# A change to a kernel

A Trainium2 kernel in raw Bass. Each change is traced through the code before it is run; then its result is given, and at the end why.

## The inputs

From the reference program:

~~~python
kernel_name = 'mk_prb_d1_jaxref_r8_938b06'
~~~

The reference program's inputs, by name, type and shape:

~~~text
L0_attn_x: float32 [16, 256, 128]
L0_attn_ln1_w: float32 [128]
L0_attn_ln1_b: float32 [128]
L0_attn_Wqk: float32 [32, 128]
L0_attn_bqk: float32 [32]
L0_attn_Wv: float32 [256, 128]
L0_attn_bv: float32 [256]
L0_attn_Wg: float32 [256, 128]
L0_attn_bg: float32 [256]
L0_attn_Wo: float32 [128, 256]
L0_attn_bo: float32 [128]
L0_attn_ln2_w: float32 [128]
L0_attn_ln2_b: float32 [128]
L0_attn_gamma: float32 [4, 32]
L0_attn_beta: float32 [4, 32]
L0_attn_pos_emb: float32 [65]
L0_ffn_W_r: float32 [128, 128]
L0_ffn_W_k: float32 [128, 128]
L0_ffn_W_v: float32 [128, 128]
L0_ffn_mu_r: float32 [128]
L0_ffn_mu_k: float32 [128]
~~~

## The kernel

This version passes the check below. Parts that the changes do not touch are left out, as marked.

~~~python
from contextlib import ExitStack
import concourse.bass as bass
from concourse import mybir
ALU = mybir.AluOpType
ACT = mybir.ActivationFunctionType
AXIS = mybir.AxisListType
F32 = mybir.dt.float32
BF16 = mybir.dt.bfloat16
F32R = mybir.dt.float32r
P = 128
SEQ = 256
D = 128
QK = 32
E = 256
EC = E // P
GROUP = 64
HG = P // GROUP
UNIT = 512
NB = UNIT // SEQ
NT = UNIT // P
NG = UNIT // GROUP
NX = 4
BLOCK = 32
HT = NT // 2
MAX_REL = 32
WARM = 13
EPS = 1e-5
W_QK, W_V, W_G, W_O, W_R, W_K, W_F = 0, 64, 320, 576, 832, 960, 1088
W_ALL = 1216
V_LN1W, V_LN1B, V_MUR, V_MUK, V_BG, V_BQK, V_HEADS = 0, 1, 2, 3, 4, 6, 7
V_ALL = 11
R_BV, R_BO, R_LN2W, R_LN2B = 0, 256, 384, 512
R_POS = R_ALL = 640
C_ID, C_ROPE, C_HEADEYE = 0, 128, 384
C_FLIP = C_ALL = 416
def block_kernel(nc, x, weights, vectors, rows, consts, out):
    tokens = x.shape[0] * x.shape[1]
    units = tokens // UNIT
    final = units - 1
    assert x.shape[1] == SEQ and tokens % UNIT == 0 and units >= NX
    x_units = x.rearrange("(u b) (t p) d -> u p (b t) d", b=NB, p=P)
    out_units = out.rearrange("(u b) (t p) d -> u p (b t) d", b=NB, p=P)
    ratio_rows = nc.dram_tensor("ratio_rows", (2, UNIT), F32, kind="Internal").ap()
    with ExitStack() as ctx:
        def sb(name, shape, dt=F32):
            return ctx.enter_context(nc.sbuf_tensor(name, shape, dt))
        def sem(name):
            return ctx.enter_context(nc.semaphore(name))
# ... lines 49 to 51 left out
        row = sb("row", [P, R_ALL])
# ... lines 53 to 63 left out
        wo = sb("wo", [P, EC, D])
        wo_sum = sb("wo_sum", [P, EC])
        bo_sum = sb("bo_sum", [P, 1])
        bo = sb("bo", [P, D])
        X = [sb(f"X{b}", [P, NT, D]) for b in range(NX)]
        st = sb("st", [P, NT, 6])
        mv = [sb(f"mv{p}", [P, NT, 2]) for p in range(2)]
        var = [sb(f"var{p}", [P, 2, NT]) for p in range(2)]
        rstd = [sb(f"rstd{p}", [P, 2, NT]) for p in range(2)]
        q_half = sb("q_half", [P, NT])
        q = sb("q", [P, BLOCK])
        qT = [sb(f"qT{p}", [P, BLOCK]) for p in range(2)]
        Q = [sb(f"Q{p}", [P, UNIT]) for p in range(2)]
        minus = [sb(f"minus{p}", [P, NT]) for p in range(2)]
        minus0 = sb("first_minus", [P, NT])
        shift = sb("shift", [P, NT])
        xa = sb("xa", [P, NT, D])
        xhi = sb("xhi", [P, UNIT], F32R)
        xlo = sb("xlo", [P, UNIT], F32R)
        shift0 = sb("first_shift", [P, NT])
        xn0 = sb("xn0", [P, NT, D])
        xnT = sb("xnT", [P, NB, SEQ + 1])
        step = sb("step", [P, NB, SEQ])
        xr = sb("xr", [P, NB, SEQ])
        xk = sb("xk", [P, NB, SEQ])
        kr = sb("kr", [P, UNIT])
        kact = sb("kact", [P, UNIT])
        rt = sb("rt", [P, UNIT])
        ffn = sb("ffn", [P, UNIT])
        xb = sb("xb", [P, NT, D])
        rest = sb("rest", [P, UNIT])
        s = sb("s", [2 * QK, UNIT])
        Z = sb("Z", [P, NB, SEQ])
        qb = sb("qb", [P, UNIT])
        kb = sb("kb", [P, UNIT])
        lk = sb("lk", [P, NT, QK])
        v = sb("v", [P, NT, E])
        g = [sb(f"g{p}", [P, EC, UNIT]) for p in range(2)]
        a1 = sb("a1", [P, NT, GROUP])
        a2 = sb("a2", [P, NT, P])
        kvs = sb("kvs", [3 * QK, NB, E], F32R)
        lqs = sb("lqs", [3 * QK, UNIT], F32R)
        gated = sb("gated", [P, EC, UNIT])
        squared = sb("squared", [P, D])
        power = sb("power", [P, NT])
        st2 = sb("st2", [P, NT, 6])
        mv2 = sb("mv2", [P, NT, 2])
        var3 = sb("var3", [P, NT])
        rstd3 = sb("rstd3", [P, NT])
        Y = [sb(f"Y{p}", [P, NT, D]) for p in range(2)]
        ps = ctx.enter_context(nc.psum_tensor("ps", [P, 8, 512], F32))
        ln2w, ln2b = row[:, R_LN2W:R_LN2W + D], row[:, R_LN2B:R_LN2B + D]
        ident = cst[:, C_ID:C_ID + P]
        rope = cst[:, C_ROPE:C_ROPE + SEQ]
        p_att = p_v = ps[:, 0:2, :]
        p_kv = p_heads = ps[:, 2, :]
        p_g = ps[:, 3:5, :]
        p_k = ps[:, 4, :]
        p_r = p_ffn = ps[:, 5, :]
        p_o = ps[:, 6, :]
        p_scores = p_qk = ps[:, 7, :]
        p_column, p_row = ps[:, 7, 0:EC + 1], ps[:, 2, E:2 * E]
        p_last = [ps[:, b, 0:D] for b in (3, 4, 6, 2)]
        def p_xa(n):
            return ps[:, (5, 6)[n] if n < 2 else 3, :]
        w_loaded, vec_loaded, cst_loaded = sem("w_loaded"), sem("vec_loaded"), sem("cst_loaded")
        row_loaded, w_rest_loaded, rope_loaded = sem("row_loaded"), sem("w_rest_loaded"), sem("rope_loaded")
        flip_loaded, bias_loaded = sem("flip_loaded"), sem("bias_loaded")
        ident_loaded, bv_loaded = sem("ident_loaded"), sem("bv_loaded")
        first_loaded = [sem(f"first_loaded{h}") for h in range(2)]
        x_loaded = [sem(f"x_loaded{b}") for b in range(NX)]
        q_stored = sem("q_stored")
        q_loaded = [sem(f"q_loaded{p}") for p in range(2)]
        lq_copied = sem("lq_copied")
        y_stored = [sem(f"y_stored{p}") for p in range(2)]
        setup_pool, idle_ready, heads_built = sem("setup_pool"), sem("idle_ready"), sem("heads_built")
        ln1b_ready, wf_ready, bo_ready = sem("ln1b_ready"), sem("wf_ready"), sem("bo_ready")
        minus0_ready, shift0_ready = sem("minus0_ready"), sem("shift0_ready")
        w_split, pbias_done, pbias_ready = sem("w_split"), sem("pbias_done"), sem("pbias_ready")
        row_done, row_ready = sem("row_done"), sem("row_ready")
        sums_ready, means_ready, wo_ready = sem("sums_ready"), sem("means_ready"), sem("wo_ready")
        vbias_ready, obias_ready, marks_set = sem("vbias_ready"), sem("obias_ready"), sem("marks_set")
        first_var_ready, first_rstd_ready = sem("first_var_ready"), sem("first_rstd_ready")
        stats_ready, aggr_ready, var_ready = sem("stats_ready"), sem("aggr_ready"), sem("var_ready")
        rstd_ready, q_half_ready = sem("rstd_ready"), sem("q_half_ready")
        q_ready, qT_ready = sem("q_ready"), sem("qT_ready")
        minus_ready, shift_ready = sem("minus_ready"), sem("shift_ready")
        xn_ready, xnT_done = sem("xn_ready"), sem("xnT_done")
        xa_ready, xaT_done = sem("xa_ready"), sem("xaT_done")
        xhi_ready, xlo_ready, xnT_ready = sem("xhi_ready"), sem("xlo_ready"), sem("xnT_ready")
        step_ready, mix_ready = sem("step_ready"), sem("mix_ready")
        qk_done, s_ready, Z_ready = sem("qk_done"), sem("s_ready"), sem("Z_ready")
        heads_done = sem("heads_done")
        heads_ready, lk_ready = sem("heads_ready"), sem("lk_ready")
        g_done, g_ready, v_done, v_ready = sem("g_done"), sem("g_ready"), sem("v_done"), sem("v_ready")
        scores_done, a1_ready, a2_ready = sem("scores_done"), sem("a1_ready"), sem("a2_ready")
        k_done, kr_ready, kact_ready = sem("k_done"), sem("kr_ready"), sem("kact_ready")
        r_done, rt_ready = sem("r_done"), sem("rt_ready")
        ffnv_done, ffn_ready = sem("ffnv_done"), sem("ffn_ready")
        xb_ready, rest_ready = sem("xb_ready"), sem("rest_ready")
        kv_done, kvh_ready, kv_ready = sem("kv_done"), sem("kvh_ready"), sem("kv_ready")
        kv_copied, last_kv_copied = sem("kv_copied"), sem("last_kv_copied")
        lq_ready = sem("lq_ready")
        att_done, gated_ready, o_done = sem("att_done"), sem("gated_ready"), sem("o_done")
        power_ready, last_rest_ready = sem("power_ready"), sem("last_rest_ready")
        stats3_ready, aggr3_ready, var3_ready, rstd3_ready, o1_ready, y_ready = (
            sem("stats3_ready"), sem("aggr3_ready"), sem("var3_ready"), sem("rstd3_ready"),
            sem("o1_ready"), sem("y_ready"))
        def gate_order(n):
            return range(EC) if n == 0 else range(EC - 1, -1, -1)
        def wait_input(eng, n):
            if n == 0:
                for h in range(2):
                    eng.wait_ge(first_loaded[h], 16)
            else:
                eng.wait_ge(x_loaded[n % NX], 16 * (n // NX if n % NX == 0 else n // NX + 1))
        def store_tile(eng, t):
            eng.wait_ge(y_ready, NT * final + t + 1)
            eng.dma_start(out_units[final][:, t:t + 1, :], Y[final % 2][:, t:t + 1, :]
                          ).then_inc(y_stored[final % 2], 16)
        block = ctx.enter_context(nc.Block())
        @block.sync
        def _(sp):
            def load(n):
                if n >= NX:
                    sp.wait_ge(xa_ready, NT * (n - NX + 1))
                    sp.wait_ge(xb_ready, n - NX + 1)
                sp.dma_start(X[n % NX][:], x_units[n]).then_inc(x_loaded[n % NX], 16)
            def store_ratio(n):
                sp.wait_ge(qT_ready, n)
                if n >= 3:
                    sp.wait_ge(q_loaded[n % 2], 16 * ((n - 1) // 2))
                blocks = ratio_rows[n % 2].rearrange("(t b j) -> b t j", t=NT, j=BLOCK)
                for b in range(P // BLOCK):
                    sp.dma_start(blocks[b], qT[n % 2][b * BLOCK:b * BLOCK + NT, :]).then_inc(q_stored, 16)
            def spread_ratio(n):
                sp.wait_ge(q_stored, 16 * (P // BLOCK) * n)
                if n >= 3:
                    sp.wait_ge(xnT_ready, n - 1)
                sp.dma_start(Q[n % 2][:], ratio_rows[n % 2:n % 2 + 1, :].to_broadcast([P, UNIT])
                             ).then_inc(q_loaded[n % 2], 16)
            def copy_kv(u):
                sp.wait_ge(kvh_ready, NB * EC * (u + 1))
                sp.dma_start(kvs[QK:2 * QK, :, :].bitcast(F32), kvs[0:QK, :, :].bitcast(F32)
                             ).then_inc(kv_copied, 16)
            def store(n):
                sp.wait_ge(y_ready, NT * (n + 1))
                sp.dma_start(out_units[n], Y[n % 2][:]).then_inc(y_stored[n % 2], 16)
# ... lines 212 to 215 left out
            sp.dma_start(Z[2 * QK:P, :, :], lower.unsqueeze(1).to_broadcast([P - 2 * QK, NB, SEQ])
                         ).then_inc(rope_loaded, 16)
            flip = consts[0:GROUP, C_FLIP:C_FLIP + GROUP]
            sp.dma_start(kb[GROUP:P, :].rearrange("p (c j) -> p c j", c=NG),
                         flip.unsqueeze(1).to_broadcast([GROUP, NG, GROUP])).then_inc(flip_loaded, 16)
            skewed = bass.AP(rows.tensor, R_POS, [[1, GROUP], [0, NG], [1, GROUP]])
            sp.dma_start(qb[GROUP:P, :].rearrange("p (c i) -> p c i", c=NG), skewed
                         ).then_inc(bias_loaded, 16)
            sp.dma_start(w[:, W_O:W_ALL], weights[:, W_O:W_ALL]).then_inc(w_rest_loaded, 16)
# ... lines 225 to 227 left out
            spread_ratio(1)
            for u in range(units):
                if u < final:
                    copy_kv(u)
                if u:
                    store(u - 1)
                if u == 0:
                    store_ratio(2)
                    spread_ratio(2)
                if u and u + 2 < units:
                    store_ratio(u + 2)
                    spread_ratio(u + 2)
                if u + NX < units:
                    load(u + NX)
            for t in range(0, NT, 2):
                store_tile(sp, t)
            for p in range(2):
                stores = (units + 1 - p) // 2 + (NT - 1 if p == final % 2 else 0)
                sp.wait_ge(y_stored[p], 16 * stores)
        @block.gpsimd
        def _(pool):
# ... lines 249 to 251 left out
            for b in range(NB):
                pool.memset(xnT[:, b, 0:1], 0.0).then_inc(setup_pool, 1)
            pool.memset(a2[:], 0.0).then_inc(setup_pool, 1)
            pool.memset(kb[0:QK, :], 0.0).then_inc(setup_pool, 1)
            pool.memset(q[:], 0.0).then_inc(setup_pool, 1)
            pool.wait_ge(idle_ready, 1)
            pool.wait_ge(setup_pool, 5 + NB)
            def rstds(n):
                pool.wait_ge(var_ready, 2 * (n + 1))
                if n >= 3:
                    pool.wait_ge(q_ready, n - 2)
                if n >= 2:
                    pool.wait_ge(xa_ready, NT * (n - 1))
                    pool.wait_ge(xn_ready, NT)
                pool.tensor_tensor(rstd[n % 2][:], var[n % 2][:], mhalf[:], ALU.pow).then_inc(rstd_ready, 1)
            def shifts(n):
                pool.wait_ge(rstd_ready, n + 1)
                if n >= 3:
                    pool.wait_ge(xa_ready, NT * n)
                pool.wait_ge(minus_ready, n - 1)
                pool.tensor_tensor(shift[:], minus[n % 2][:], rstd[n % 2][:, 1, :], ALU.mult
                                   ).then_inc(shift_ready, 1)
            def half_ratios(n):
                pool.wait_ge(rstd_ready, n + 1)
                if n >= 2:
                    pool.wait_ge(q_ready, n - 1)
                pool.tensor_tensor(q_half[:], rstd[n % 2][:, 0, :], var[n % 2][:, 1, :], ALU.mult
                                   ).then_inc(q_half_ready, 1)
            def ratios(n):
                pool.wait_ge(q_half_ready, n)
                if n >= 2:
                    pool.wait_ge(qT_ready, n - 1)
                pool.tensor_tensor(q[:, 0:NT], q_half[:], rstd[n % 2][:, 1, :], ALU.mult
                                   ).then_inc(q_ready, 1)
            def steps(n):
                pool.wait_ge(xnT_ready, n + 1)
                if n:
                    pool.wait_ge(mix_ready, 2 * n)
                pool.tensor_tensor(step[:], xnT[:, :, 1:SEQ + 1], xnT[:, :, 0:SEQ],
                                   ALU.subtract).then_inc(step_ready, 1)
            def rotary_inputs(n):
                pool.wait_ge(s_ready, n + 1)
                if n:
                    pool.wait_ge(heads_done, n)
                pool.tensor_tensor(Z[0:2 * QK, :, :], s[:].rearrange("p (b n) -> p b n", b=NB),
                                   rope[0:2 * QK, :].unsqueeze(1).to_broadcast([2 * QK, NB, SEQ]),
                                   ALU.mult).then_inc(Z_ready, 1)
            def low_queries(n, before, count):
                pool.wait_ge(before, count)
                pool.wait_ge(heads_ready, 3 * (n + 1))
                if n:
                    pool.wait_ge(att_done, EC * n)
                pool.tensor_tensor(lqs[QK:2 * QK, :], qb[0:QK, :], lqs[0:QK, :].bitcast(F32),
                                   ALU.subtract).then_inc(lq_ready, 1)
                pool.wait_ge(lq_ready, n + 1)
            def residuals(u):
                pool.wait_ge(row_loaded, 16)
                wait_input(pool, u)
                if u:
                    pool.wait_ge(rest_ready, u)
                pool.tensor_tensor(xb[:], X[u % NX][:], ln2b.unsqueeze(1).to_broadcast([P, NT, D]),
                                   ALU.add).then_inc(xb_ready, 1)
            def squares(u):
                pool.wait_ge(kr_ready, u + 1)
                if u:
                    pool.wait_ge(ffnv_done, u)
                pool.tensor_tensor(kact[:], kr[:], kr[:], ALU.mult).then_inc(kact_ready, 1)
            def rests(u):
                pool.wait_ge(ffn_ready, u + 1)
                pool.wait_ge(xb_ready, u + 1)
                if u:
                    pool.wait_ge(y_ready, NT * u)
                pool.tensor_tensor(rest[:], ffn[:], xb[:].rearrange("p t d -> p (t d)"),
                                   ALU.add).then_inc(rest_ready, 1)
            def rstd3s(u):
                pool.wait_ge(var3_ready, u + 1)
                if u:
                    pool.wait_ge(y_ready, NT * u)
                pool.tensor_tensor(rstd3[:], var3[:], mhalf[:, 0, :], ALU.pow).then_inc(rstd3_ready, 1)
            for h in range(2):
                half = slice(h * HT, (h + 1) * HT)
                pool.wait_ge(first_var_ready, h + 1)
                pool.tensor_tensor(rstd[0][:, 1, half], var[0][:, 1, half], mhalf[:, 1, half], ALU.pow
                                   ).then_inc(first_rstd_ready, 1)
            pool.wait_ge(var_ready, 2)
            pool.tensor_tensor(rstd[0][:, 0, :], var[0][:, 0, :], mhalf[:, 0, :], ALU.pow
                               ).then_inc(rstd_ready, 1)
            pool.wait_ge(rstd_ready, 1)
            pool.wait_ge(minus0_ready, 1)
            pool.tensor_tensor(shift0[:], minus0[:], rstd[0][:, 0, :], ALU.mult).then_inc(shift0_ready, 1)
            pool.wait_ge(cst_loaded, 16)
            pool.wait_ge(vec_loaded, 16)
            for h in range(4):
                pool.tensor_scalar(heads[:, h * QK:(h + 1) * QK], cst[:, C_HEADEYE:C_HEADEYE + QK],
                                   vec[:, V_HEADS + h:V_HEADS + h + 1], None, ALU.mult
                                   ).then_inc(heads_built, 1)
            rstds(1)
            half_ratios(1)
            ratios(1)
            pool.wait_ge(qT_ready, 1)
            steps(0)
            pool.wait_ge(xa_ready, 2 * NT)
            low_queries(0, step_ready, 1)
            pool.wait_ge(sums_ready, 2)
            pool.tensor_scalar(wo_sum[:], wo_sum[:], -1.0 / D, None, ALU.mult).then_inc(means_ready, 1)
            pool.tensor_scalar(bo_sum[:], bo_sum[:], -1.0 / D, None, ALU.mult).then_inc(means_ready, 1)
            residuals(0)
            rstds(2)
            shifts(2)
            squares(0)
            rotary_inputs(1)
            half_ratios(2)
            ratios(2)
            steps(1)
            pool.wait_ge(mix_ready, 4)
            rests(0)
            low_queries(1, rest_ready, 1)
            for u in range(1, units):
                if u == 1:
                    rstd3s(0)
                    squares(1)
                    rstds(3)
                    shifts(3)
                    rotary_inputs(2)
                    half_ratios(3)
                    ratios(3)
                    steps(2)
                    residuals(1)
                    rstds(4)
                else:
                    if u + 2 < units:
                        shifts(u + 2)
                        half_ratios(u + 2)
                        ratios(u + 2)
                    rstd3s(u - 1)
                    squares(u)
                    if u < final:
                        rotary_inputs(u + 1)
                        steps(u + 1)
                    residuals(u)
                    if u + 3 < units:
                        rstds(u + 3)
                if u + 1 < units:
                    rests(u)
                    low_queries(u + 1, rest_ready, u + 1)
            pool.wait_ge(ffn_ready, units)
            pool.wait_ge(xb_ready, units)
            pool.wait_ge(y_ready, NT * final)
            pool.tensor_tensor(rest[:, 0:HT * D], ffn[:, 0:HT * D],
                               xb[:, 0:HT, :].rearrange("p t d -> p (t d)"), ALU.add).then_inc(rest_ready, 1)
            for i, (first, end) in enumerate(((0, HT), (HT, HT + 1), (HT + 1, NT))):
                pool.wait_ge(var3_ready, final + i + 1)
                pool.tensor_tensor(rstd3[:, first:end], var3[:, first:end], mhalf[:, 0, first:end], ALU.pow
                                   ).then_inc(rstd3_ready, 1)
        @block.vector
        def _(dve):
            def stats(n, tiles=range(NT)):
                wait_input(dve, n)
                for t in tiles:
                    dve.bn_stats(st[:, t, :], X[n % NX][:, t, :]).then_inc(stats_ready, 1)
            def first_variances():
                for h in range(2):
                    half = slice(h * HT, (h + 1) * HT)
                    dve.wait_ge(first_loaded[h], 16)
                    for t in range(h * HT, (h + 1) * HT):
                        dve.bn_stats(st[:, t, :], X[0][:, t, :]).then_inc(stats_ready, 1)
                    dve.wait_ge(stats_ready, HT * (h + 1))
                    for t in range(h * HT, (h + 1) * HT):
                        dve.bn_aggr(mv[0][:, t, :], st[:, t, :]).then_inc(aggr_ready, 1)
                    dve.wait_ge(aggr_ready, HT * (h + 1))
                    dve.tensor_scalar(var[0][:, 1, half], mv[0][:, half, 1], 1.0 + EPS, EPS * EPS, ALU.mult,
                                      ALU.add).then_inc(first_var_ready, 1)
                dve.tensor_scalar(var[0][:, 0, :], mv[0][:, :, 1], EPS, None, ALU.add
                                  ).then_inc(var_ready, 2)
                dve.tensor_scalar(minus0[:], mv[0][:, :, 0], -1.0, None, ALU.mult).then_inc(minus0_ready, 1)
            def variances(n):
                dve.wait_ge(stats_ready, NT * (n + 1))
                for t in range(NT):
                    dve.bn_aggr(mv[n % 2][:, t, :], st[:, t, :]).then_inc(aggr_ready, 1)
                dve.wait_ge(aggr_ready, NT * (n + 1))
                if n == 2:
                    dve.wait_ge(rstd_ready, 1)
                if n >= 3:
                    dve.wait_ge(q_ready, n - 2)
                dve.tensor_scalar(var[n % 2][:, 0, :], mv[n % 2][:, :, 1], EPS, None, ALU.add
                                  ).then_inc(var_ready, 1)
                dve.tensor_scalar(var[n % 2][:, 1, :], mv[n % 2][:, :, 1], 1.0 + EPS, EPS * EPS, ALU.mult,
                                  ALU.add).then_inc(var_ready, 1)
                if n >= 2:
# ... lines 441 to 444 left out
            def normalize(n, tiles=range(NT)):
# ... lines 446 to 448 left out
                for t in tiles:
                    if n == 0 and t % HT == 0:
                        dve.wait_ge(first_rstd_ready, t // HT + 1)
                    dve.tensor_scalar(xa[:, t, :], X[n][:, t, :], mv[n][:, t, 0:1],
                                      rstd[n][:, 1, t:t + 1], ALU.subtract, ALU.mult).then_inc(xa_ready, 1)
            def transposed_mixed():
                dve.wait_ge(xnT_done, 1)
                dve.wait_ge(setup_pool, 5 + NB)
                dve.tensor_copy(xnT[:, :, 1:SEQ + 1], p_o.rearrange("p (b n) -> p b n", b=NB)
                                ).then_inc(xnT_ready, 1)
            def flip_ratios(n):
                dve.wait_ge(q_ready, n)
                if n >= 3:
                    dve.wait_ge(q_stored, 16 * (P // BLOCK) * (n - 2))
                dve.transpose(qT[n % 2][:], q[:]).then_inc(qT_ready, 1)
            def low_part(n):
                dve.wait_ge(xhi_ready, n + 1)
                if n:
                    dve.wait_ge(v_done, 2 * n)
                dve.tensor_tensor(xlo[:], p_xa(n), xhi[:].bitcast(F32), ALU.subtract
                                  ).then_inc(xlo_ready, 1)
            def rescale(n):
                dve.wait_ge(q_loaded[n % 2], 16 * ((n - 1) // 2 + 1))
                dve.wait_ge(xhi_ready, n + 1)
                dve.wait_ge(mix_ready, 2 * n)
                dve.tensor_tensor(xnT[:, :, 1:SEQ + 1], p_xa(n).rearrange("p (b n) -> p b n", b=NB),
                                  Q[n % 2][:].rearrange("p (b n) -> p b n", b=NB), ALU.mult
                                  ).then_inc(xnT_ready, 1)
# ... lines 477 to 496 left out
            def low_kv(u):
                for b in range(NB):
                    for c in range(EC):
                        at = slice((EC * b + c) * QK, (EC * b + c + 1) * QK)
                        wide = slice(c * P, (c + 1) * P)
                        dve.wait_ge(kvh_ready, EC * (NB * u + b) + c + 1)
                        dve.scalar_tensor_tensor(out=kvs[2 * QK:3 * QK, b, wide], in0=p_kv[at, 0:P],
                                                 scalar=1.0 / SEQ, in1=kvs[0:QK, b, wide].bitcast(F32),
                                                 op0=ALU.mult, op1=ALU.subtract).then_inc(kv_ready, 1)
            def gate(u):
                dve.wait_ge(g_ready, EC * (u + 1))
                if u:
                    dve.wait_ge(o_done, u)
                for b in range(NB):
                    at = slice(b * SEQ, (b + 1) * SEQ)
                    for c in range(EC):
                        if b == 0:
                            dve.wait_ge(att_done, EC * u + c + 1)
                        dve.tensor_tensor(gated[:, c, at], p_att[:, c, at], g[u % 2][:, c, at], ALU.mult
                                          ).then_inc(gated_ready, 1)
            def feed_forward(u):
                dve.wait_ge(rt_ready, u + 1)
                if u:
                    dve.wait_ge(rest_ready, u)
                dve.wait_ge(ffnv_done, u + 1)
                dve.scalar_tensor_tensor(out=ffn[:], in0=rt[:], scalar=1.0, in1=p_ffn,
                                         op0=ALU.add, op1=ALU.mult).then_inc(ffn_ready, 1)
            def out_stats(u):
                dve.wait_ge(o_done, u + 1)
                for t in range(NT):
                    dve.bn_stats(st2[:, t, :], p_o[:, t * D:(t + 1) * D]).then_inc(stats3_ready, 1)
# ... lines 528 to 535 left out
            def out_scale(u):
                by_tile = p_o.rearrange("p (t d) -> p t d", t=NT)
                dve.tensor_tensor(by_tile, by_tile, ln2w.unsqueeze(1).to_broadcast([P, NT, D]), ALU.mult
                                  ).then_inc(o1_ready, 1)
            def normalized(u, t):
                tile = p_o[:, t * D:(t + 1) * D] if u < final else p_last[t]
                dve.scalar_tensor_tensor(out=Y[u % 2][:, t, :], in0=tile,
                                         scalar=rstd3[:, t:t + 1], in1=rest[:, t * D:(t + 1) * D],
                                         op0=ALU.mult, op1=ALU.add).then_inc(y_ready, 1)
# ... lines 545 to 552 left out
            def split_weights():
                dve.wait_ge(w_split, 1)
                dve.scalar_tensor_tensor(out=wlo[:], in0=w[:, 0:W_O], scalar=vec[:, V_LN1W:V_LN1W + 1],
                                         in1=whi[:].bitcast(F32), op0=ALU.mult, op1=ALU.subtract
                                         ).then_inc(w_split, 1)
            def wide_columns():
                dve.wait_ge(idle_ready, 1)
                dve.wait_ge(vec_loaded, 16)
                dve.tensor_scalar(ln1b_wide[:], idle[:], 0.0, vec[:, V_LN1B:V_LN1B + 1], ALU.mult, ALU.add
                                  ).then_inc(ln1b_ready, 1)
            def column_biases():
                dve.wait_ge(pbias_done, 1)
                dve.tensor_tensor(pbias[:], vec[:, V_BG:V_BG + EC + 1], p_column,
                                  ALU.add).then_inc(pbias_ready, 1)
            def output_sums():
                dve.wait_ge(w_rest_loaded, 16)
                dve.tensor_reduce(wo_sum[:], w[:, W_O:W_O + EC * D].rearrange("p (c d) -> p c d", c=EC),
                                  AXIS.X, ALU.add).then_inc(sums_ready, 1)
                dve.wait_ge(row_loaded, 16)
                dve.tensor_reduce(bo_sum[:], row[:, R_BO:R_BO + D], AXIS.X, ALU.add).then_inc(sums_ready, 1)
# ... lines 573 to 603 left out
            linear_keys(1)
            for u in range(1, units):
                if u == 1:
                    out_stats(0)
# ... lines 608 to 614 left out
                    output(0)
                elif u < final:
                    out_stats(u - 1)
                    low_part(u + 1)
# ... lines 619 to 622 left out
                    output(u - 1)
                else:
                    out_stats(u - 1)
                    out_variances(u - 1)
# ... lines 627 to 629 left out
                    output(u - 1, range(HT, NT))
                if u + 2 < units:
                    flip_ratios(u + 2)
                if u < final:
                    if u + 3 < units:
                        stats(u + 3)
                    gate(u)
                    if u + 3 < units:
                        variances(u + 3)
                    mix(u + 1)
                    feed_forward(u)
                    linear_keys(u + 1)
            u = final
            gate(u)
            feed_forward(u)
# ... lines 645 to 647 left out
            dve.tensor_tensor(rest[:, HT * D:], ffn[:, HT * D:], xb[:, HT:NT, :].rearrange("p t d -> p (t d)"),
                              ALU.add).then_inc(last_rest_ready, 1)
            def last_variances(first, end):
                dve.wait_ge(power_ready, end)
                dve.tensor_scalar(var3[:, first:end], power[:, first:end], 1.0 / D, EPS, ALU.mult, ALU.add
                                  ).then_inc(var3_ready, 1)
            def last_scale(tiles, count):
                dve.tensor_tensor(tiles, tiles, ln2w.unsqueeze(1).to_broadcast([P, count, D]), ALU.mult
                                  ).then_inc(o1_ready, 1)
# ... lines 657 to 676 left out
        def _(act):
            def normalize(n, tiles=range(NT)):
                act.wait_ge(shift_ready, n - 1)
                act.wait_ge(xaT_done, n)
                for t in tiles:
                    act.activation(xa[:, t, :], X[n % NX][:, t, :], ACT.Identity,
                                   bias=shift[:, t:t + 1], scale=rstd[n % 2][:, 1, t:t + 1]
                                   ).then_inc(xa_ready, 1)
            def normalize_mixed(tiles):
                act.wait_ge(shift0_ready, 1)
                for t in tiles:
                    act.activation(xn0[:, t, :], X[0][:, t, :], ACT.Identity, bias=shift0[:, t:t + 1],
                                   scale=rstd[0][:, 0, t:t + 1]).then_inc(xn_ready, 1)
            def high_part(n):
                act.wait_ge(xaT_done, n + 1)
                if n:
                    act.wait_ge(v_done, 2 * n)
                act.activation(xhi[:], p_xa(n), ACT.Identity).then_inc(xhi_ready, 1)
            def silu_qk(n):
                act.wait_ge(qk_done, n + 1)
                if n:
                    act.wait_ge(Z_ready, n)
                act.activation(s[:], p_qk[0:2 * QK, :], ACT.Silu, bias=pbias[0:2 * QK, EC:EC + 1]
                               ).then_inc(s_ready, 1)
            def move_heads(n):
                act.wait_ge(heads_done, n + 1)
                if n:
                    act.wait_ge(scores_done, n)
                    act.wait_ge(lq_ready, n)
                act.activation(kb[QK:2 * QK, :], p_heads[2 * QK:3 * QK, :], ACT.Identity).then_inc(heads_ready, 1)
                act.activation(qb[0:2 * QK, :], p_heads[0:2 * QK, :], ACT.Identity).then_inc(heads_ready, 1)
            def high_queries(n):
                if n:
                    act.wait_ge(att_done, EC * n)
                act.activation(lqs[0:QK, :], p_heads[0:QK, :], ACT.Identity).then_inc(heads_ready, 1)
            def copy_queries(n):
                act.wait_ge(heads_ready, 3 * (n + 1))
                act.dma_start(lqs[2 * QK:3 * QK, :].bitcast(F32), lqs[0:QK, :].bitcast(F32)
                              ).then_inc(lq_copied, 16)
            def silu_gate(n, i):
                c = gate_order(n)[i]
                act.wait_ge(g_done, EC * n + i + 1)
                if n >= 2:
                    act.wait_ge(gated_ready, NB * EC * (n - 1))
                act.activation(g[n % 2][:, c, :], p_g[:, c, :], ACT.Silu, bias=pbias[:, c:c + 1]
                               ).then_inc(g_ready, 1)
            def value_biases(n, h):
                if n:
                    act.wait_ge(gated_ready, NB * EC * n - EC + h + 1)
                act.activation(p_v[:, h, :].rearrange("p (t e) -> p t e", t=2),
                               row[:, R_BV:R_BV + E].unsqueeze(1).to_broadcast([P, 2, E]),
                               ACT.Identity).then_inc(vbias_ready, 1)
            def silu_values(u):
                for h in range(2):
                    act.wait_ge(v_done, 2 * u + h + 1)
                    if u:
                        act.wait_ge(att_done, EC * u)
                    act.activation(v[:, 2 * h:2 * h + 2, :].rearrange("p t e -> p (t e)"),
                                   p_v[:, h, :], ACT.Silu).then_inc(v_ready, 1)
            def scores_relu(u):
                act.wait_ge(scores_done, u + 1)
                act.activation(a1[:].rearrange("p t i -> p (t i)"), p_scores[:, 0:NT * GROUP], ACT.Relu,
                               scale=1.0 / GROUP).then_inc(a1_ready, 1)
            def scores_square(u):
                act.wait_ge(a1_ready, u + 1)
                if u:
                    act.wait_ge(att_done, EC * u)
                else:
                    act.wait_ge(setup_pool, 5 + NB)
                for h in range(HG):
                    at = slice(h * GROUP, (h + 1) * GROUP)
                    act.activation(a2[at, :, at], a1[at, :, :], ACT.Square).then_inc(a2_ready, 1)
            def keys_relu(u):
                act.wait_ge(k_done, u + 1)
                if u:
                    act.wait_ge(kact_ready, u)
                act.activation(kr[:], p_k, ACT.Relu).then_inc(kr_ready, 1)
            def sigmoid(u):
                act.wait_ge(r_done, u + 1)
                if u:
                    act.wait_ge(ffn_ready, u)
                act.activation(rt[:], p_r, ACT.Tanh, scale=0.5).then_inc(rt_ready, 1)
            def high_kv(u):
# ... lines 760 to 762 left out
                for b in range(NB):
                    for c in range(EC):
                        at = slice((EC * b + c) * QK, (EC * b + c + 1) * QK)
                        act.activation(kvs[0:QK, b, c * P:(c + 1) * P], p_kv[at, 0:P], ACT.Identity,
                                       scale=1.0 / SEQ).then_inc(kvh_ready, 1)
                if u == final:
                    act.wait_ge(kvh_ready, NB * EC * (u + 1))
                    act.activation(kvs[QK:2 * QK, :, :], kvs[0:QK, :, :].bitcast(F32), ACT.Identity
                                   ).then_inc(last_kv_copied, 1)
            def halve_values():
                act.wait_ge(w_rest_loaded, 16)
                act.activation(wf[:], w[:, W_F:W_F + D], ACT.Identity, scale=0.5).then_inc(wf_ready, 1)
            def centre_bias():
                act.wait_ge(means_ready, 2)
                act.wait_ge(row_loaded, 16)
                act.activation(bo[:], row[:, R_BO:R_BO + D], ACT.Identity, bias=bo_sum[:, 0:1]
                               ).then_inc(bo_ready, 1)
            def centre_weights():
                for c in range(EC):
                    act.activation(wo[:, c, :], w[:, W_O + c * D:W_O + (c + 1) * D], ACT.Identity,
                                   bias=wo_sum[:, c:c + 1]).then_inc(wo_ready, 1)
            def output_bias(u):
                act.wait_ge(bo_ready, 1)
                if u:
                    act.wait_ge(y_ready, NT * u)
                else:
                    act.wait_ge(marks_set, 1)
                act.activation(p_o.rearrange("p (t d) -> p t d", t=NT),
# ... lines 791 to 849 left out
            normalize(2, range(HT, NT))
            for u in range(1, units):
                silu_values(u)
                if u == 1:
# ... lines 854 to 866 left out
                    move_heads(2)
                else:
                    if u < final:
                        high_part(u + 1)
                    scores_relu(u)
                    scores_square(u)
                    keys_relu(u)
                    high_kv(u)
                    if u < final:
                        silu_qk(u + 1)
                        silu_gate(u + 1, 0)
                        silu_gate(u + 1, 1)
                    sigmoid(u)
                    if u < final:
                        output_bias(u)
                    else:
                        last_output_bias(u)
                    if u + 2 < units:
                        normalize(u + 2)
                    if u < final:
                        move_heads(u + 1)
                        value_biases(u + 1, 0)
                        value_biases(u + 1, 1)
                if u < final:
                    high_queries(u + 1)
                    copy_queries(u + 1)
            for t in range(NT):
                act.wait_ge(o_done, units + t)
                if t:
                    act.wait_ge(power_ready, t)
# ... lines 897 to 901 left out
        def _(pe):
            def tile(t):
                return slice(t * P, (t + 1) * P)
            def warm_up():
                pe.wait_ge(idle_ready, 1)
                keep_warm(WARM, (0, 1, 6))
            def keep_warm(count, banks):
                for i in range(count):
                    pe.matmul(ps[:, banks[i % len(banks)], :], idle[:],
                              idle[:].unsqueeze(1).to_broadcast([P, NT, P]), start=True, stop=True)
            def mark_output():
                pe.wait_ge(xlo_ready, 2)
                pe.wait_ge(xnT_ready, 2)
                pe.matmul(p_o, idle[:], idle[:].unsqueeze(1).to_broadcast([P, NT, P]), start=True, stop=True
                          ).then_inc(marks_set, 1)
            def column_products():
# ... lines 918 to 920 left out
                for c in range(EC + 1):
                    at = W_G + c * P if c < EC else W_QK
                    last = pe.matmul(p_column[:, c:c + 1], w[:, at:at + P], b, start=True, stop=True)
                last.then_inc(pbias_done, 1)
            def row_product():
                pe.wait_ge(ln1b_ready, 1)
                pe.matmul(p_row, ln1b_wide[:], w[:, W_V:W_V + E], start=True, stop=False)
            def add_row_bias():
                pe.wait_ge(bv_loaded, 16)
                pe.wait_ge(setup_pool, 5 + NB)
                pe.matmul(p_row, ones[:], bv[:], start=False, stop=True).then_inc(row_done, 1)
            def transposes_mixed():
                for t in range(NT):
                    pe.wait_ge(xn_ready, t + 1)
                    last = pe.transpose(p_o[:, tile(t)], xn0[:, t, :], ident)
                last.then_inc(xnT_done, 1)
            def transposes(n):
                if n == 1:
                    pe.wait_ge(xnT_ready, 1)
                if n > 1:
                    pe.wait_ge(g_ready, EC * n)
                for t in range(NT):
                    pe.wait_ge(xa_ready, NT * n + t + 1)
                    last = pe.transpose(p_xa(n)[:, tile(t)], xa[:, t, :], ident)
                last.then_inc(xaT_done, 1)
            def project(n, dst, at):
                pe.matmul(dst, whi[:, at:at + P], xhi[:], start=True, stop=False)
                pe.matmul(dst, wlo[:, at:at + P], xhi[:], start=False, stop=False)
                pe.wait_ge(xlo_ready, n + 1)
                return pe.matmul(dst, whi[:, at:at + P], xlo[:], start=False, stop=True)
            def project_qk(n):
                pe.wait_ge(xhi_ready, n + 1)
                if n:
                    pe.wait_ge(a1_ready, n)
                else:
                    pe.wait_ge(pbias_ready, 1)
                project(n, p_qk, W_QK).then_inc(qk_done, 1)
            def project_gate(n):
                if n:
                    pe.wait_ge(kr_ready, n)
                for i, c in enumerate(gate_order(n)):
                    if n > 1 and i == 1:
                        pe.wait_ge(xnT_ready, n + 1)
                    project(n, p_g[:, c, :], W_G + c * P).then_inc(g_done, 1)
            def rotary_heads(n):
                if n:
                    pe.wait_ge(kv_ready, NB * EC * n)
                else:
                    pe.wait_ge(heads_built, 4)
                    pe.wait_ge(rope_loaded, 16)
                    pe.wait_ge(row_ready, 1)
                pe.wait_ge(Z_ready, n + 1)
                pe.matmul(p_heads, heads[:], Z[:].rearrange("p b n -> p (b n)"), start=True, stop=True
                          ).then_inc(heads_done, 1)
            def project_values(n):
                wv = slice(W_V, W_V + E)
                for h in range(2):
                    pe.wait_ge(vbias_ready, 2 * n + h + 1)
                    for t in range(2):
                        at = tile(2 * h + t)
                        dst = p_v[:, h, t * E:(t + 1) * E]
                        pe.matmul(dst, xhi[:, at], whi[:, wv], start=False, stop=False, skip_group_check=True)
                        pe.matmul(dst, xhi[:, at], wlo[:, wv], start=False, stop=False, skip_group_check=True)
                        last = pe.matmul(dst, xlo[:, at], whi[:, wv], start=False, stop=True,
                                         skip_group_check=True)
                    last.then_inc(v_done, 1)
            def scores(u):
                if u == 0:
                    pe.wait_ge(flip_loaded, 16)
                    pe.wait_ge(bias_loaded, 16)
                    pe.wait_ge(setup_pool, 5 + NB)
                pe.wait_ge(heads_ready, 3 * u + 2)
                for t in range(NT):
                    for h in range(HG):
                        at = slice(t * P + h * GROUP, t * P + (h + 1) * GROUP)
                        last = pe.matmul(p_scores[h * GROUP:(h + 1) * GROUP, t * GROUP:(t + 1) * GROUP],
                                         kb[:, at], qb[:, at], start=True, stop=True)
                last.then_inc(scores_done, 1)
            def mix_keys(u):
                pe.wait_ge(w_rest_loaded, 16)
                pe.wait_ge(g_ready, EC * (u + 1))
                pe.wait_ge(mix_ready, 2 * u + 1)
                pe.matmul(p_k, w[:, W_K:W_K + D], xk[:].rearrange("p b n -> p (b n)"),
                          start=True, stop=True).then_inc(k_done, 1)
            def receptance(u):
                if u:
                    pe.wait_ge(ffn_ready, u)
                else:
                    pe.wait_ge(xnT_ready, 1)
                pe.wait_ge(mix_ready, 2 * (u + 1))
                for t in range(NT):
                    last = pe.matmul(p_r[:, tile(t)], xr[:].rearrange("p b n -> p (b n)")[:, tile(t)],
                                     w[:, W_R:W_R + D], start=True, stop=True)
                last.then_inc(r_done, 1)
            def keys_by_values(u):
                pe.wait_ge(v_ready, 2 * (u + 1))
                pe.wait_ge(heads_ready, 3 * (u + 1))
                pe.wait_ge(lk_ready, P // BLOCK * (u + 1))
                for t in range(2):
                    for b in range(NB):
                        for c in range(EC):
                            last = pe.matmul(p_kv[(EC * b + c) * QK:(EC * b + c + 1) * QK, 0:P],
                                             lk[:, 2 * b + t, :], v[:, 2 * b + t, c * P:(c + 1) * P],
                                             start=(t == 0), stop=(t == 1))
                last.then_inc(kv_done, 1)
            def quadratic(u):
                pe.wait_ge(a2_ready, HG * (u + 1))
                for c in range(EC):
                    for t in range(NT):
                        pe.matmul(p_att[:, c, tile(t)], v[:, t, c * P:(c + 1) * P], a2[:, t, :],
                                  start=(t == 0), stop=False, skip_group_check=True)
            def linear(u):
                pe.wait_ge(lq_ready, u + 1)
                pe.wait_ge(lq_copied, 16 * (u + 1))
                pe.wait_ge(kv_ready, NB * EC * (u + 1))
                if u < final:
                    pe.wait_ge(kv_copied, 16 * (u + 1))
                else:
                    pe.wait_ge(last_kv_copied, 1)
                for c in range(EC):
                    for b in range(NB):
                        last = pe.matmul(p_att[:, c, b * SEQ:(b + 1) * SEQ], kvs[:, b, c * P:(c + 1) * P],
                                         lqs[:, b * SEQ:(b + 1) * SEQ], start=False, stop=True,
                                         skip_group_check=True)
                    last.then_inc(att_done, 1)
            def mix_values(u):
                pe.wait_ge(wf_ready, 1)
                pe.wait_ge(rt_ready, u + 1)
                pe.wait_ge(kact_ready, u + 1)
                for t in range(NT):
                    last = pe.matmul(p_ffn[:, tile(t)], kact[:, tile(t)], wf[:], start=True, stop=True)
                last.then_inc(ffnv_done, 1)
            def project_output(u):
                pe.wait_ge(wo_ready, EC)
                for t in range(NT):
                    dst = p_o[:, tile(t)] if u < final else p_last[t]
                    if u < final:
                        pe.wait_ge(obias_ready, u + 1)
                    else:
                        pe.wait_ge(obias_ready, u + max(t, 1))
                    if t % HT == 0:
                        pe.wait_ge(gated_ready, EC * (NB * u + t // HT + 1))
                    for c in range(EC):
                        last = pe.matmul(dst, gated[:, c, tile(t)], wo[:, c, :],
                                         start=False, stop=(c == EC - 1), skip_group_check=True)
                    if u == final or t == NT - 1:
                        last.then_inc(o_done, 1)
            warm_up()
            column_products()
            pe.wait_ge(ident_loaded, 16)
            transposes(0)
            row_product()
            add_row_bias()
            pe.wait_ge(w_split, 2)
            project_qk(0)
            project_gate(0)
            transposes_mixed()
            rotary_heads(0)
            project_values(0)
            scores(0)
            mix_keys(0)
            receptance(0)
            transposes(1)
            keys_by_values(0)
            quadratic(0)
            project_qk(1)
            project_gate(1)
            linear(0)
            mark_output()
            mix_values(0)
            rotary_heads(1)
            project_output(0)
            project_values(1)
            for u in range(1, units):
                scores(u)
                mix_keys(u)
                if u == 1:
                    transposes(2)
                receptance(u)
                keys_by_values(u)
                if u + 1 < units:
                    project_qk(u + 1)
                if u == 1:
                    quadratic(u)
                if u + 1 < units:
                    project_gate(u + 1)
                if u > 1:
                    quadratic(u)
                if u + 1 < units:
                    rotary_heads(u + 1)
                linear(u)
                mix_values(u)
                if 1 < u < units - 2:
                    transposes(u + 2)
                project_output(u)
                if u == 1:
                    transposes(3)
                if u + 1 < units:
                    project_values(u + 1)
def constants():
    import numpy as np
    half = QK // 2
    c = np.zeros((P, C_FLIP + GROUP), np.float32)
    c[:, C_ID:C_ID + P] = np.eye(P)
    inv = np.float32(10000.0) ** (-np.arange(half, dtype=np.float32) / np.float32(half))
    angle = np.arange(SEQ, dtype=np.float32)[None, :] * inv.astype(np.float32)[:, None]
    cos, sin = np.cos(angle.astype(np.float64)), np.sin(angle.astype(np.float64))
    table = np.concatenate([cos, cos, -sin, sin])
    c[:, C_ROPE:C_ROPE + SEQ] = np.concatenate([table, table])
    c[:, C_HEADEYE:C_HEADEYE + QK] = np.tile(np.eye(QK), (4, 1))
    c[0:GROUP, C_FLIP:C_FLIP + GROUP] = GROUP * np.eye(GROUP)[::-1]
    return c
def kernel(L0_attn_x, L0_attn_ln1_w, L0_attn_ln1_b, L0_attn_Wqk, L0_attn_bqk, L0_attn_Wv, L0_attn_bv,
           L0_attn_Wg, L0_attn_bg, L0_attn_Wo, L0_attn_bo, L0_attn_ln2_w, L0_attn_ln2_b, L0_attn_gamma,
           L0_attn_beta, L0_attn_pos_emb, L0_ffn_W_r, L0_ffn_W_k, L0_ffn_W_v, L0_ffn_mu_r, L0_ffn_mu_k):
    import numpy as np
    import concourse.bacc as bacc
    from concourse.bass_utils import run_bass_kernel_spmd
    x = np.ascontiguousarray(L0_attn_x)
    half = QK // 2
    swap = np.r_[half:QK, 0:half]
    wo = np.asarray(L0_attn_Wo).T
    weights = np.concatenate(
        [L0_attn_Wqk.T, np.asarray(L0_attn_Wqk)[swap].T, L0_attn_Wv.T, L0_attn_Wg.T, wo[:P], wo[P:],
         L0_ffn_W_r.T, L0_ffn_W_k.T, L0_ffn_W_v.T], axis=1)
    vectors = np.zeros((P, V_ALL), np.float32)
    vectors[:, V_LN1W] = L0_attn_ln1_w
    vectors[:, V_LN1B] = L0_attn_ln1_b
    vectors[:, V_MUR] = L0_ffn_mu_r
    vectors[:, V_MUK] = L0_ffn_mu_k
    vectors[:, V_BG:V_BG + EC] = np.asarray(L0_attn_bg).reshape(EC, P).T
    bqk, gamma, beta = np.asarray(L0_attn_bqk), np.asarray(L0_attn_gamma), np.asarray(L0_attn_beta)
    vectors[0:2 * QK, V_BQK] = np.concatenate([bqk, bqk[swap]])
    heads = np.concatenate([gamma.T, gamma.T[swap], beta.T, beta.T[swap]])
    vectors[:, V_HEADS:V_HEADS + 4] = heads[:, [1, 0, 2, 3]]
    away = np.minimum(np.abs(np.arange(P) - (GROUP - 1)), MAX_REL)
    reach = np.asarray(L0_attn_pos_emb)[away]
    ins = {
        "x": x, "weights": np.ascontiguousarray(weights), "vectors": vectors,
        "rows": np.concatenate([L0_attn_bv, L0_attn_bo, L0_attn_ln2_w, L0_attn_ln2_b, reach]),
        "consts": constants(),
    }
    nc = bacc.Bacc("TRN2", target_bir_lowering=False, num_devices=1)
    args = {name: nc.dram_tensor(f"in_{name}", a.shape, mybir.dt.from_np(a.dtype),
                                 kind="ExternalInput").ap() for name, a in ins.items()}
    out = nc.dram_tensor("out_y", x.shape, F32, kind="ExternalOutput").ap()
    block_kernel(nc, out=out, **args)
    r = run_bass_kernel_spmd(nc, [{f"in_{name}": a for name, a in ins.items()}], core_ids=[0])
    return r.results[0]["out_y"]
~~~

## The check

Each version is built for the chip and then run in the instruction-level simulator with its race detector on. The run must end, and the outputs must be finite and agree with the reference within bounds. A version can fail by a data race, a semaphore race, a deadlock, NaN or inf, wrong values, a read of memory that it has not written, or a refusal by the build. The simulator fills memory that was never written with NaN and refuses most reads of bytes that still belong to an earlier tile.

## Change 1, to the kernel above

~~~diff
--- before.py
+++ after.py
@@ -371,8 +371,8 @@
                     rstd3s(0)
                     squares(1)
                     rstds(3)
+                    rotary_inputs(2)
                     shifts(3)
-                    rotary_inputs(2)
                     half_ratios(3)
                     ratios(3)
                     steps(2)
@@ -1023,12 +1023,16 @@
                                              lk[:, 2 * b + t, :], v[:, 2 * b + t, c * P:(c + 1) * P],
                                              start=(t == 0), stop=(t == 1))
                 last.then_inc(kv_done, 1)
-            def quadratic(u):
+            def quadratic_group(t, h, c, first):
+                at = slice(h * GROUP, (h + 1) * GROUP)
+                tokens = slice(t * P + h * GROUP, t * P + (h + 1) * GROUP)
+                pe.matmul(p_att[:, c, tokens], v[at, t, c * P:(c + 1) * P], a2[at, t, at],
+                          start=first, stop=False, skip_group_check=True)
+            def quadratic(u, swap):
                 pe.wait_ge(a2_ready, HG * (u + 1))
-                for c in range(EC):
-                    for t in range(NT):
-                        pe.matmul(p_att[:, c, tile(t)], v[:, t, c * P:(c + 1) * P], a2[:, t, :],
-                                  start=(t == 0), stop=False, skip_group_check=True)
+                for t in range(NT):
+                    for h in range(HG):
+                        quadratic_group(t, h, (h + swap) % EC, t == 0 and not swap)
             def linear(u):
                 pe.wait_ge(lq_ready, u + 1)
                 pe.wait_ge(lq_copied, 16 * (u + 1))
@@ -1082,8 +1086,9 @@
             receptance(0)
             transposes(1)
             keys_by_values(0)
-            quadratic(0)
+            quadratic(0, 0)
             project_qk(1)
+            quadratic(0, 1)
             project_gate(1)
             linear(0)
             mark_output()
@@ -1097,16 +1102,16 @@
                 if u == 1:
                     transposes(2)
                 receptance(u)
-                keys_by_values(u)
-                if u + 1 < units:
+                if u == final:
+                    quadratic(u, 0)
+                    keys_by_values(u)
+                    quadratic(u, 1)
+                else:
+                    keys_by_values(u)
                     project_qk(u + 1)
-                if u == 1:
-                    quadratic(u)
-                if u + 1 < units:
+                    quadratic(u, 0)
                     project_gate(u + 1)
-                if u > 1:
-                    quadratic(u)
-                if u + 1 < units:
+                    quadratic(u, 1)
                     rotary_heads(u + 1)
                 linear(u)
                 mix_values(u)
~~~

### Trace

1. Hunks in order.
 - Pool, u == 1: `rotary_inputs(2)` now precedes `shifts(3)`. Touches s, Z, shift; s_ready, heads_done, Z_ready, shift_ready.
 - PE: `quadratic` becomes 64-row products `quadratic_group(t, h, c, first)` on p_att (banks 0, 1), v, a2; `swap` picks the bank per half.
 - PE prologue: `quadratic(0, 0)`, `project_qk(1)`, `quadratic(0, 1)`, `project_gate(1)`.
 - PE loop: for u < final the order is keys_by_values, project_qk, quadratic 0, project_gate, quadratic 1, rotary_heads, linear. For u == final it is quadratic 0, keys_by_values, quadratic 1, linear.

2. Pool move: can it deadlock? `rotary_inputs(2)` waits s_ready 3 and heads_done 2. heads_done 2 comes from `rotary_heads(1)`, before the PE loop. s_ready 3 is `silu_qk(2)`, which needs qk_done 3, i.e. `project_qk(2)` at u = 1, which needs xhi_ready 3, xlo_ready 3 and a1_ready 2. xhi_ready 3 needs `transposes(2)` (xa_ready 12, g_ready 4); xa_ready 12 needs `normalize(2)`, which needs shift_ready 1 from `shifts(2)`, already issued. None of this needs shift_ready 2.

3. Who consumes `shifts(3)`? Among printed lines only ACT `normalize(3)`, waiting shift_ready 2. If it stood before `silu_qk(2)` on ACT there would be a cycle. The ACT lines for u == 1 are left out, so this stays open. For u > 1 `normalize(u + 2)` comes after `silu_qk(u + 1)`, `sigmoid` and the output bias, and PE runs `transposes(3)` only after `project_output(1)`; a late placement is consistent. `half_ratios(3)` and `ratios(3)` already followed `rotary_inputs(2)`, so `flip_ratios(3)` on DVE gains no new dependency. The waits in `shifts(3)` itself (rstd_ready 4, xa_ready 12, minus_ready 2) are only reached later. Part of `variances` is left out, but `variances(4)` writes minus[0], whose reader is `shifts(2)`.

4. Operands of a group, h = 1, t = 3, c = 0: lhsT is v[64:128, 3, 0:128], rhs is a2[64:128, 3, 64:128], output ps[:, 0, 448:512]. K = 64, both inputs start at partition 64, output 128 partitions by 64 fp32 columns, inside one bank. A start at 64 is a legal row position by the Trainium skill's tensor-engine page. Both operands are F32.

5. Is the value the same? a2 is memset to zero and `scores_square` writes only a2[at, :, at], the diagonal blocks. The old 128-row product for tokens of half h summed v rows of half h with a2 and added zeros for the other half. Restricting the rows drops only zeros, so the result holds.

6. Accumulation bits. `first` is `t == 0 and not swap`. Quadratic 0: (t0, h0) writes bank 0 columns 0:64 with start=True and clears bank 0; (t0, h1) writes bank 1 columns 64:128 with start=True and clears bank 1. t = 1..3 find clear bits and overwrite: bank 0 gets 128:192, 256:320, 384:448; bank 1 gets 192:256, 320:384, 448:512. Quadratic 1, start=False: h0 goes to bank 1 columns 0:64, 128:192 and so on; h1 to bank 0 columns 64:128 and so on. Those bits are still clear, so it overwrites the old values. All 512 columns of both banks are then written once, and `linear` with start=False adds. M = 128 covers all quadrants, so the per-quadrant behaviour of the bits does not mix groups. The two starts lie in different banks and cannot clear each other.

7. Does anything disturb banks 0 and 1 between the two calls? project_qk writes bank 7, project_gate banks 3 and 4, keys_by_values bank 2, rotary_heads bank 2. `project_values(u + 1)` and its bias come after att_done and gated_ready. Nothing intervenes.

8. Row tiles. The Trainium skill's PSUM page warns that two TensorE writes from different row tiles into one bank and quadrant collide. In quadratic 0, row tile 0 writes only bank 0 and row tile 64 only bank 1; in quadratic 1 the assignment is reversed. The crossover is the place to test: (t3, h1, bank 1) then (t0, h0, bank 1). Between them stand full-row products: project_qk(1) at u = 0, project_gate for 1 <= u < final, keys_by_values at final (K = 128). These occupy both row halves, so the two tiles do not run side by side. At final `linear` follows directly, with K = 96 from row 0: it overlaps rows 64:96 of the last h1 product and is not a disjoint row tile; matmuls also complete in program order.

9. Ordering at u == final, the new hazard. Formerly `keys_by_values` waited `v_ready, 2 * (u + 1)` before any quadratic read v or overwrote p_v. Now `quadratic(final, 0)` runs first, with only `pe.wait_ge(a2_ready, HG * (u + 1))`. Does a2_ready stand for silu_values? ACT order in the loop is `silu_values(u)` first, then `scores_relu(u)`, `scores_square(u)`. a2_ready reaches 2·units only by the last Square of the final unit, issued after both Silu instructions. ACT is a strict FIFO by the skill's pages and the increment is attached to the engine instruction, firing on completion.

10. Is FIFO enough, given that issue is not completion? `scores_square` additionally stops at `act.wait_ge(a1_ready, u + 1)`, so scores_relu, behind both Silus in the same FIFO, has completed before Square starts. The Silu reads of banks 0 and 1 and writes of v thus lie behind a same-engine wait. This code counts on in-order completion elsewhere, as in `last.then_inc` and the gated_ready counts. The residual doubt is whether the detector carries order across different semaphores of one engine; nothing printed shows it refusing that.

11. Deadlock in the moved PE order. Middle trip u = 2: quadratic(2, 0) waits a2_ready 6 before project_gate(3). On ACT, scores_square(2) precedes silu_qk(3) and silu_gate(3, ·), and waits att_done 4, already passed on PE in `linear(1)`. project_gate(3) then waits kr_ready 3 from keys_relu(2), later on ACT but independent of the gate. At final, quadratic 0 waits scores_square(final), which needs scores_done only; PE issued `scores(final)` earlier. v_ready, lk_ready and heads_ready for keys_by_values depend on nothing after it (linear_keys is left out, but its relation to keys_by_values is unchanged). u = 0 adds no wait.

12. Later overwrites: silu_values(u + 1) and scores_square(u + 1) wait att_done EC·(u + 1), incremented by `linear`, issued after quadratic 1. PE completes matmuls in order, so v and a2 are safe. att_done counts are unchanged.

13. Weighing. Values, bits, banks and row tiles hold. The riskiest new access is the final unit's read of v and write of p_att ahead of the v_ready wait; `act.wait_ge(a1_ready, u + 1)` in scores_square with ACT's FIFO order closes it. The unseen place of normalize(3) is the other doubt, a deadlock if early. The forecast is a pass; a data race at the final unit would be the first failure otherwise.

Verdict before the run: it passes the check (chance of passing: 73 in 100).

### Result

The version failed with a data race.

~~~text
PsumBankConflict: PSUM bank conflict (core 0): PE WRITE(ps) and the earlier PE WRITE(ps) both use PSUM bank 1, partitions 0-31, and nothing orders them: the earlier instruction is PE instruction #81 and engine PE is only synchronized with PE instructions through #65. PSUM collision: two Tensor Engine matmuls from different row tiles (stationary operands at SBUF partitions 64 and 0, tiling mode 64x128) write the same PSUM bank quadrant (partitions 0-127 and 0-127) without ordering. The PE array runs different row tiles of one tiling mode concurrently; on trn2 this is NRT error 1004 (PSUM_COLLISION) at 4 or more fp32 columns per matmul and silently wrong sums at 1-2 columns.
Prior Instruction I-1760 :  PE Matmult out=[dt.float32@ps_set+960:[[4096, 128], [1, 64]]] in=[dt.float32@a2_set+33216:[[512, 64], [1, 64]], dt.float32@v_set+66432:[[1024, 64], [1, 128]]] start_tensor_calc=False stop_tensor_calc=False tile_size=(64, 128) tile_position=(64, 0) 
Current Instruction I-1768 :  PE Matmult wait:S[a2_ready]>=2 out=[dt.float32@ps_set+512:[[4096, 128], [1, 64]]] in=[dt.float32@a2_set:[[512, 64], [1, 64]], dt.float32@v_set+128:[[1024, 64], [1, 128]]] start_tensor_calc=False stop_tensor_calc=False tile_size=(64, 128) tile_position=(0, 0) 
~~~

## Trying a fix

The message names the crossover of step 8 at u == 0. I-1760 is PE #81: `ps_set+960` is bank 1, column 448, from row tile 64, so t = 3, h = 1, c = 1 of `quadratic(0, 0)`. I-1768 writes `ps_set+512`, bank 1, column 0, from row tile 0: the first product of `quadratic(0, 1)`. Its only wait, `a2_ready` >= 2, was already met, and PE is synchronized only through #65. `project_qk(1)` between them supplies no wait, nor do `project_gate` and `keys_by_values` in later trips. The lines splitting `quadratic` by `swap` set it off. A repair must make PE wait for completion of the first call's last product. One semaphore inside `quadratic` covers both banks and every u; between units, `att_done` through `scores_square` to `a2_ready` already orders them.

~~~diff
--- before.py
+++ after.py
@@ -166,4 +166,5 @@
         lq_ready = sem("lq_ready")
         att_done, gated_ready, o_done = sem("att_done"), sem("gated_ready"), sem("o_done")
+        quadratic_done = sem("quadratic_done")
         power_ready, last_rest_ready = sem("power_ready"), sem("last_rest_ready")
         stats3_ready, aggr3_ready, var3_ready, rstd3_ready, o1_ready, y_ready = (
@@ -1027,11 +1028,15 @@
                 at = slice(h * GROUP, (h + 1) * GROUP)
                 tokens = slice(t * P + h * GROUP, t * P + (h + 1) * GROUP)
-                pe.matmul(p_att[:, c, tokens], v[at, t, c * P:(c + 1) * P], a2[at, t, at],
-                          start=first, stop=False, skip_group_check=True)
+                return pe.matmul(p_att[:, c, tokens], v[at, t, c * P:(c + 1) * P], a2[at, t, at],
+                                 start=first, stop=False, skip_group_check=True)
             def quadratic(u, swap):
                 pe.wait_ge(a2_ready, HG * (u + 1))
+                if swap:
+                    pe.wait_ge(quadratic_done, u + 1)
                 for t in range(NT):
                     for h in range(HG):
-                        quadratic_group(t, h, (h + swap) % EC, t == 0 and not swap)
+                        last = quadratic_group(t, h, (h + swap) % EC, t == 0 and not swap)
+                if not swap:
+                    last.then_inc(quadratic_done, 1)
             def linear(u):
                 pe.wait_ge(lq_ready, u + 1)
~~~

The last product of `quadratic(u, 0)` raises `quadratic_done` to u + 1, and `quadratic(u, 1)` waits for that count, so both row tiles of the first call have finished before the banks are exchanged. The next increment follows the wait in PE order, and the producer precedes it, so neither a semaphore race nor a deadlock arises. What remains is the final unit's early read of `v` and the unseen place of `normalize(3)`; both look sound, the second only likely. Chance of passing: 85 in 100.

The patched version passed the check.

The run confirms that the new wait closes the reported pair; the patched version was not run on a chip. It cures the fault and keeps the split. "supplies no wait" is too strong: `project_qk(1)` waits for `xhi_ready`, `a1_ready` and `xlo_ready`, and `project_gate` and `keys_by_values` have waits of their own, but none of these is on the first pass. "must" is too strong as well: the 128-row products of the passing kernel need no such wait. That `normalize(3)` is well placed was a guess at left-out lines. No run tested the Pool move alone.

## Why change 1 failed

The deciding rule stands in the message and in the Trainium skill's PSUM page: different row tiles may not access one bank at the same time, and software must synchronize them. Disjoint columns do not help.

Whether the pair would collide on the chip is unclear (not run): three full-row matmuls of `project_qk(1)` lie between the two writes.

The passing kernel used `v[:, t, ...]` and `a2[:, t, :]`: 128 rows, no row tiles.

The trace in hindsight. Step 8 found the exact pair, "(t3, h1, bank 1) then (t0, h0, bank 1)", cited the skill's warning, and closed it with "These occupy both row halves, so the two tiles do not run side by side." The page it cited asks software for synchronization, which for this checker work lying between does not supply. Asking which wait of PE proves completion of the first pass before the second would have shown none: `quadratic` waited only on `a2_ready`, which was already met. In-order completion, also cited there, was not accepted by the checker as order between row tiles.

Step 13 therefore wrongly concluded that "banks and row tiles hold" and named the wrong riskiest access; the fault came in unit 0, not the final unit. The early final-unit read of `v` in steps 9 and 10 is kept by the patched version, which passed, as is the Pool move in steps 2 and 3; neither was reported. Step 11 says that `scores_square(final)` needs `scores_done` only. It also waits for `att_done`, and `silu_values(final)`, earlier on ACT, waits for `v_done`; PE issues the producers of both before `quadratic(final, 0)`, so no deadlock follows. The bit arithmetic in step 6 holds.

To carry over. When a full-height matmul is split into row tiles, and different row tiles of one tiling mode write one PSUM bank and quadrant, find there the last write of one row tile and the first of the other, and require between them a wait on a semaphore that proves the former's completion, or an explicit drain of PE. Full-row matmuls lying between them do not count as order for this checker.
